# A change to a kernel

A Trainium2 kernel in raw Bass. Each change is traced through the code before it is run; then its result is given, and at the end why.

## The inputs

From the reference program:

~~~python
kernel_name = 'mk_flamingo_gated_d2_seqx_r4_0fbf85'
~~~

The reference program's inputs, by name, type and shape:

~~~text
x: float32 [4, 512, 256]
ctx_1024: float32 [4, 512, 256]
g_xattn: float32 [2]
g_ffn: float32 [2]
L0_xattn_Wq: float32 [256, 256]
L0_xattn_bq: float32 [256]
L0_xattn_Wk: float32 [256, 256]
L0_xattn_bk: float32 [256]
L0_xattn_Wv: float32 [256, 256]
L0_xattn_bv: float32 [256]
L0_xattn_Wo: float32 [256, 256]
L0_xattn_bo: float32 [256]
L0_ffn_W1: float32 [1024, 256]
L0_ffn_b1: float32 [1024]
L0_ffn_W2: float32 [256, 1024]
L0_ffn_b2: float32 [256]
L1_xattn_Wq: float32 [256, 256]
L1_xattn_Wk: float32 [256, 256]
L1_xattn_Wv: float32 [256, 256]
L1_ffn_W_router: float32 [256, 4]
L1_ffn_W1: float32 [4, 256, 1024]
L1_ffn_b1: float32 [4, 1024]
L1_ffn_Wo: float32 [1024, 256]
L1_ffn_bo: float32 [256]
L1_ffn_ln_gamma: float32 [256]
L1_ffn_ln_beta: float32 [256]
~~~

## The kernel

This version passes the check below. Parts that the changes do not touch are left out, as marked.

~~~python
from contextlib import ExitStack
import numpy as np
import concourse.bass as bass
from concourse import mybir
ALU = mybir.AluOpType
ACT = mybir.ActivationFunctionType
AX = mybir.AxisListType.X
F32 = mybir.dt.float32
F32R = mybir.dt.float32r
BF16 = mybir.dt.bfloat16
F16 = mybir.dt.float16
P = 128
B, S, D = 4, 512, 256
T = B * S // P
QT = S // P
H, DH = 16, 16
C = D // P
FF = 1024
FC = FF // P
E = 4
HG = 4
# ... lines 22 to 28 stand in the diff
HALF = P // 2
KS = 3 * DH
MP = 2
NB = 12
PAIRS = HG // 2 * QT
# ... lines 34 to 36 left out
UNITS = 4
PROBS = 6
# ... lines 39 to 46 left out
def constants():
# ... lines 48 to 52 left out
    last, inner = tile == QT - 1, (tile > 0) & (tile < QT - 1)
    slope = np.where(last, rate, -rate).astype(np.float32)
    turn = np.where(inner, np.float32(2.0) * rate, 0.0).astype(np.float32)
# ... lines 56 to 69 left out
HOT = 32 + E
PARTS = ("hi", "lo")
PRODUCTS = ((0, 0), (0, 1), (1, 0))
def gated_blocks_program(nc, a, out):
    with ExitStack() as ctx:
        def dram(name, shape, dt):
            return nc.dram_tensor(name, shape, dt, kind="Internal").ap()
        def sb(name, shape, dt=F32, scope=ctx):
            return scope.enter_context(nc.sbuf_tensor(name, shape, dt))
        planes_dram = {(l, s): dram(f"planes_{l}_{s}", [G, 2, DH, HG, S], F32) for l in range(2) for s in "qk"}
        x = sb("x", [P, T, D])
        xn = sb("xn", [P, T, D])
        ident = sb("ident_sb", [P, P])
# ... lines 83 to 102 left out
        with ExitStack() as pro:
            ctxT = sb("ctxT", [P, C, B * S], F32, pro)
            w_qkv = {s_: sb(f"w_{s_}", [P, C, D], F32, pro) for s_ in "qkv"}
            w_o = sb("w_o", [P, C, D], F32, pro)
            bias_v = sb("bias_v", [P, D], F32, pro)
            bias_o = sb("bias_o", [P, D], F32, pro)
            bias_2 = sb("bias_2", [P, D], F32, pro)
            tmp = sb("tmp", [P, 2, D], F32, pro)
            ones = sb("ones", [P, P], F32, pro)
            with ExitStack() as rows_:
                xT = sb("xT", [P, C, B * S], F32, rows_)
            with ExitStack() as rows_:
# ... lines 115 to 118 left out
        with ExitStack() as moe:
            w1_e_raw = sb("w1_e_raw", [P, E, C, FF], F32, moe)
            w_mo_raw = sb("w_mo_raw", [P, FC, D], F32, moe)
        x3_parts.append(sb("x3_lo", [P, C, S], F32R))
# ... lines 123 to 150 stand in the diff
            w1_q = sb("w1_q", [P, C, FF], F32R, ffn)
            w2_q = sb("w2_q", [P, FC, D], F32R, ffn)
        with ExitStack() as moe:
            w1_parts = [sb(f"w1_{h}", [P, E, C, FF], F32R, moe) for h in PARTS]
            w_mo_parts = [sb(f"w_mo_{h}", [P, FC, D], F32R, moe) for h in PARTS]
            b1_parts = sb("b1_parts", [P, FF], F32R, moe)
            select = sb("select", [P, E, P], F32R, moe)
            with ExitStack() as raw_:
                b1_raw = sb("b1_raw", [P, FF], F32, raw_)
            hid1_full = sb("hid1_full", [P, 2, S], F32, moe)
            hid1 = [sb(f"hid1_{h}", [P, FC, S], F32R, moe) for h in PARTS]
        ps = [ctx.enter_context(nc.psum_tensor(f"ps_a{i}", [P, S], F32)) for i in range(2)]
        pw = [ctx.enter_context(nc.psum_tensor(f"ps_wide{i}", [P, 2 * S], F32)) for i in range(2)]
        po = ctx.enter_context(nc.psum_tensor("ps_out", [P, S], F32))
        pm = ctx.enter_context(nc.psum_tensor("ps_misc", [P, S], F32))
        tiles_x = (ps[0], ps[1], pm)
        def wide(k):
            return pw[(k // 2) % 2][:, (k % 2) * S:(k % 2) * S + S]
# ... lines 169 to 176 stand in the diff
                sems[name] = ctx.enter_context(nc.semaphore(name))
            return sems[name]
        def wait(eng, s, v):
            if not isinstance(v, int) or v > 0:
# ... lines 181 to 187 left out
        def slot(g, c=0):
            return ((g & (RING - 1)) * 2 + c) * S
        def raw_items():
            for g in range(G + BEHIND + 2):
                for p in range(PAIRS):
                    if p == PAIRS // 2 and g >= BEHIND + 2:
                        yield ("out", g - BEHIND - 2)
                    if p == PAIRS // 2 and g == 1:
# ... lines 196 to 198 left out
        def score_items():
            for g in range(G):
                for n in range(QT * HG):
# ... lines 202 to 216 left out
        def made(l, s_, what, b, c):
            if l == 0:
                return sem(f"{what}0{s_}"), b * C + c + 1
            return sem(f"{what}1"), order_of(1, s_, b, c) + 1
        def planes_left(eng, l, n):
            for i in range(UNITS):
                wait(eng, sem(f"planes_kept{l}_{i}"), 2 * 16 * ((n - i + UNITS - 1) // UNITS))
        @block.sync
        def _(sp):
# ... lines 226 to 235 left out
            ):
                for dst, src in moves:
                    sp.dma_start(dst, src).then_inc(signal, 16)
            for b in range(1, B):
                for dst, src in (context_in(b), rows_in(b)):
                    sp.dma_start(dst, src).then_inc(sem(f"loaded_in{b}"), 16)
# ... lines 242 to 245 left out
            ):
                sp.dma_start(dst, src).then_inc(loaded_rest, 16)
            for l in range(2):
                planes_kept = [sem(f"planes_kept{l}_{i}") for i in range(UNITS)]
                def store_planes(s_, b):
                    for c in range(C):
                        u = order_of(l, s_, b, c)
                        sp.wait_ge(*made(l, s_, "planes_ready", b, c))
                        for i in range(2):
                            dst = planes_dram[l, s_][b * GB + 2 * c + i].rearrange("n d j t -> (d j) n t")
                            sp.dma_start(dst, planes[i * 64:(i + 1) * 64, u % UNITS].bitcast(F32)).then_inc(planes_kept[u % UNITS], 16)
                def load_stacks(g):
                    for s_, stack, blocks in (("q", stack_q, BLOCKS_Q), ("k", stack_k, BLOCKS_K)):
                        for block_, plane, n in blocks:
                            src = planes_dram[l, s_][g, plane:plane + n].rearrange("n d (c i) t -> (n d) i c t", i=2)
                            for i in range(2):
                                rows = slice(HALF * i + block_ * DH, HALF * i + (block_ + n) * DH)
                                sp.dma_start(stack[rows, slot(g):slot(g) + 2 * S].bitcast(F32).rearrange("r (c t) -> r c t", t=S), src[:, i]
                                             ).then_inc(sem(f"stack_loaded{l}_{g % RING}"), 16)
                def send_maximum(g):
                    sp.wait_ge(sem(f"max_kept{l}"), g + 1)
                    for i in range(2):
                        sp.dma_start(stack_q[HALF * i + KS:HALF * i + KS + MP, slot(g):slot(g) + 2 * S].bitcast(F32),
                                     max_rows[i * MP * PAIRS:(i + 1) * MP * PAIRS, g % 2, :].bitcast(F32)
                                     ).then_inc(sem(f"max_sent{l}_{g % 2}"), 16)
                if l == 0:
                    store_planes("k", 0)
                    store_planes("q", 0)
                    planes_left(sp, 0, 2 * C)
                    for g in range(RING):
                        load_stacks(g)
                    for b in range(1, B):
                        store_planes("k", b)
                        if b == B - 1:
                            send_maximum(0)
                        store_planes("q", b)
# ... lines 282 to 295 stand in the diff
                    for s_ in "kvq":
                        sp.dma_start(w_qkv[s_][:], part(a[f"L1_W{s_}"])).then_inc(sem("w_layer1"), 16)
                if l == 1:
                    sp.wait_ge(sem("vals_done1"), T // 2)
                    sp.dma_start(w1_e_raw[:], a["L1_W1"].rearrange("e (c p) n -> p e c n", p=P)).then_inc(sem("w_moe"), 16)
                    for dst, src in ((w_mo_raw[:], part(a["L1_Wo"])), (w_router[:], part(a["L1_Wr"])),
                                     (bias_mo[:], a["L1_bo"].partition_broadcast(P)),
                                     (gamma[:], a["gamma"].partition_broadcast(P)), (beta[:], a["beta"].partition_broadcast(P))):
                        sp.dma_start(dst, src).then_inc(sem("w_moe"), 16)
                for g in range(G):
                    if g + 1 < G:
                        send_maximum(g + 1)
                    if g + RING < G:
                        sp.wait_ge(sem(f"scores_done{l}"), (g + 1) * QT * HG)
                        load_stacks(g + RING)
                if l == 0:
                    sp.wait_ge(sem("normalised0"), G)
                    sp.dma_start(w1_raw[:], part(a["L0_W1"])).then_inc(sem("w_ffn0"), 16)
                    sp.dma_start(w2_raw[:], part(a["L0_W2"])).then_inc(sem("w_ffn0"), 16)
            sp.wait_ge(sem("b1_cleared"), 1)
            for row in (0, 32):
                sp.dma_start(b1_raw[row:row + E, :], a["L1_b1"]).then_inc(sem("b1_loaded"), 16)
            for b in range(B - 1):
                sp.wait_ge(sem("x_final"), b + 1)
                sp.dma_start(out[b * S:(b + 1) * S, :].rearrange("(q p) d -> p q d", p=P), x[:, b * QT:(b + 1) * QT, :]
                             ).then_inc(sem("stored"), 16)
            for t in range((B - 1) * QT, T):
                sp.wait_ge(sem("x_final"), B + t - (B - 1) * QT)
                sp.dma_start(out[t * P:(t + 1) * P, :], x[:, t, :]).then_inc(sem("stored"), 16)
            sp.wait_ge(sem("stored"), 16 * (B - 1 + QT))
        @block.tensor
        def _(pe):
            mm, tr = nc.tensor.matmul, nc.tensor.transpose
            def project(l, s_, b, c, src):
                if l == 0 and s_ == "q":
                    pe.wait_ge(*made(0, "k", "proj_high", b, c))
                elif l == 0:
                    if b > 0:
                        pe.wait_ge(*made(0, "q", "planes_ready", b - 1, c))
                elif b > 0:
                    pe.wait_ge(*made(1, s_, "proj_high" if s_ == "k" else "planes_ready", b - 1, c))
                for k in range(C):
                    last = mm(ps[c][:], w_qkv[s_][:, k, c * P:(c + 1) * P],
                              src[:, k, b * S:(b + 1) * S], start=(k == 0), stop=(k == C - 1))
                last.then_inc(made(l, s_, "proj_done", b, c)[0], 1)
            def values(l, v):
                if l == 1:
                    wait(pe, sem(f"vals_read{l}"), v - 3)
                for i in range(2):
                    t = 2 * v + i
                    for k in range(C):
# ... lines 347 to 363 stand in the diff
                    wait(pe, read, u - 3)
                    for i in range(QT):
                        last = tr(wide(u)[:, i * P:(i + 1) * P], xn[:, b * QT + i, c * P:(c + 1) * P], ident[:])
                    last.then_inc(sem(f"turned_{name}"), 1)
            def raw_free(l, item):
# ... lines 369 to 372 left out
                if past[0] == "pair":
                    pe.wait_ge(sem(f"max_done{l}"), past[1] * PAIRS + past[2] + 1)
# ... lines 375 to 378 left out
            def for_maximum(l, g, p, i, first):
                c, q = divmod(p, QT)
                if p == 0 and first:
                    pe.wait_ge(sem(f"stack_loaded{l}_{g % RING}"), 16 * LOADS * (g // RING + 1))
                if first:
                    raw_free(l, ("pair", g, p))
                at = slice(HALF * i, HALF * i + KS)
                mm(raw_slot(("pair", g, p))[:, i * S:(i + 1) * S], stack_q[at, slot(g, c) + q * P:slot(g, c) + (q + 1) * P],
                   stack_k[at, slot(g, c):slot(g, c) + S], start=True, stop=True).then_inc(sem(f"raw_done{l}"), 1)
            def first_maximum(l):
                raw_free(l, ("maximum", 0))
                pe.wait_ge(sem(f"max_split{l}"), 1)
                tr(raw_slot(("maximum", 0))[0:2 * MP * PAIRS, 0:P], max_cols[:].bitcast(F32).rearrange("p i n c -> p (i n c)"), ident[:]
                   ).then_inc(sem(f"max_turned{l}"), 1)
            def first_raws(l, n, count):
                for m in range(n, n + count):
                    g, p = divmod(m, PAIRS)
                    for i in (1, 0):
                        for_maximum(l, g, p, i, i == 1)
            def attention(l):
# ... lines 399 to 411 left out
                def turn_maximum(g):
                    score_free(("maximum", g))
                    pe.wait_ge(sem(f"max_split{l}"), g + 1)
                    tr(score_slot(("maximum", g))[0:2 * MP * PAIRS, 0:P],
                       max_cols[:].bitcast(F32).rearrange("p i n c -> p (i n c)"), ident[:]).then_inc(sem(f"max_turned{l}"), 1)
                def turn_out(g):
                    raw_free(l, ("out", g))
                    pe.wait_ge(sem(f"out_kept{l}"), g + 1)
                    for q in range(QT):
                        last = tr(raw_slot(("out", g))[:, q * P:(q + 1) * P], out_rows[:, g % 2, q * P:(q + 1) * P], ident[:])
                    last.then_inc(sem(f"out_turned{l}"), 1)
                def scores(g, k, c, i):
                    if k == 0 and c == 0 and i == 0:
                        pe.wait_ge(sem(f"max_sent{l}_{g % 2}"), 32 * (g // 2 + 1))
                    n = (g * QT + k) * HG + 2 * c + i
                    score_free(("tile", n))
                    at = slice(HALF * i, HALF * i + rows)
                    mm(score_slot(("tile", n))[:], stack_k[at, slot(g, c) + k * P:slot(g, c) + (k + 1) * P],
                       stack_q[at, slot(g, c):slot(g, c) + S], start=True, stop=True).then_inc(scores_done, 1)
                def weigh(n):
                    if n < 0:
                        return
                    g, k = divmod(n, QT)
# ... lines 435 to 440 stand in the diff
                pe.wait_ge(sem(f"rows_in{l}"), 16 * (N_ATT if l == 0 else 2))
                pe.wait_ge(sem(f"vals_read{l}"), T // 2)
                for g in range(G):
# ... lines 444 to 460 left out
                    turn_out(g)
            def turn_n0(b):
                pe.wait_ge(sem("normed0"), QT * (b + 1))
# ... lines 464 to 470 stand in the diff
                if b > 0:
                    pe.wait_ge(sem(f"loaded_in{b}"), 16 * N_IN)
                for c in range(C):
                    project(0, "k", b, c, ctxT)
                    if b > 1:
                        first_raws(0, 6 * b - 10 + c, 1)
                if b == 0:
                    pe.wait_ge(loaded_values, 16 * N_VALUES)
                for i in range(2):
                    wait(pe, sem("turned_read_n0"), (b - 1) * C + i + 1)
                    values(0, 2 * b + i)
                    if b > 1:
                        first_raws(0, 6 * b - 8 + i, 1)
                if b == B - 1:
                    first_maximum(0)
                turn_n0(b)
                pe.wait_ge(sem("turned_read_n0"), C * (b + 1))
                for c in range(C):
                    project(0, "q", b, c, xT)
                    if b > 0:
                        first_raws(0, 6 * b - 6 + c, 1)
            first_raws(0, 2 * PAIRS - 2, 2)
            for c in range(C):
                pe.wait_ge(*made(0, "q", "planes_ready", B - 1, c))
            attention(0)
            def turn_n1(b):
                pe.wait_ge(sem("normed1"), QT * (b + 1))
                turn("n1", b, sem("rows0_lo"))
            pe.wait_ge(sem("exp_done0"), QT * B * H)
            pe.wait_ge(sem("w_layer1"), 16 * 3)
            pe.wait_ge(sem("normalised0"), G)
            turn("att", 0, sem("turned_read_att"))
            for b in range(B):
                for c in range(C):
                    project(1, "k", b, c, ctxT)
# ... lines 506 to 508 left out
                for t in range(b * QT, (b + 1) * QT):
                    wait(pe, sem("oproj_tmp"), t - 1)
                    for k in range(C):
                        last = mm((po, pm)[t % 2][:, 0:D], xT[:, k, t * P:(t + 1) * P], w_o[:, k, :],
                                  start=(k == 0), stop=(k == C - 1))
                    last.then_inc(sem("oproj_done"), 1)
                wait(pe, sem("vals_read1"), 2 * b)
                if b < B - 1:
                    turn("att", b + 1, sem("turned_read_att"))
# ... lines 518 to 521 left out
                if b == 1:
                    pe.wait_ge(sem("oproj_tmp"), QT * (b + 1))
                    for w in range(2):
                        pe.wait_ge(sem("abs_sum"), w + 1)
                        mm(pm[:, D + w:D + w + 1], ones[:], quant[:, w:w + 1], start=True, stop=True
                           ).then_inc(sem("gamma_done"), 1)
# ... lines 528 to 533 stand in the diff
                                  start=(k == 0 and h == 0), stop=(k == C - 1 and h == 1))
                last.then_inc(sem("up0_done"), 1)
            def down0(b, q):
                t = b * QT + q
                if t == 0:
# ... lines 539 to 544 stand in the diff
                                  start=(f == 0 and h == 0), stop=(f == FC - 1 and h == 1))
                last.then_inc(sem("down0_done"), 1)
            pe.wait_ge(sem("vals_read1"), T // 2)
            pe.wait_ge(sem("w_quant"), 2)
            pe.wait_ge(sem("proj_high1"), B * C)
            for b in range(B):
                pe.wait_ge(sem("rows0_lo"), C * (b + 1))
                for f in range(FC):
                    up0(b, f)
                    if b > 0 and f % 2 == 1:
# ... lines 555 to 573 stand in the diff
                    pe.wait_ge(sem("normed3"), QT * (b + 1))
                    wait(pe, sem("masked_done"), 2 * E * b)
                    for c in range(C):
                        for i in range(QT):
                            last = tr(wide(c)[:, i * P:(i + 1) * P], xn[:, b * QT + i, c * P:(c + 1) * P], ident[:])
                        last.then_inc(sem("turned_n3"), 1)
                elif step == 1:
                    pe.wait_ge(sem("x3_ready"), C * (b + 1))
                    for q in range(QT):
                        for k in range(C):
                            last = mm(wide(2)[:, q * E:(q + 1) * E], x3[:, k, q * P:(q + 1) * P], w_router[:, k, :],
                                      start=(k == 0), stop=(k == C - 1))
                    last.then_inc(sem("logits_done"), 1)
                elif step == 2:
                    pe.wait_ge(sem("routed"), b + 1)
                    for q in range(QT):
                        last = tr(wide(3)[0:HOT, q * P:(q + 1) * P], onehot[:, q, :], ident[:])
                    last.then_inc(sem("hot_turned"), 1)
                else:
                    pe.wait_ge(sem("x3_low"), C * (b + 1))
                    pe.wait_ge(sem("hot_read"), b + 1)
                    for e in range(E):
                        mm(wide(e), select[0:E, e, :], onehotT[0:E, b % 2, :], start=True, stop=True).then_inc(sem("hot_spread"), 1)
            pe.wait_ge(sem("w_moe"), 16 * 6)
            pe.wait_ge(sem("exp_done1"), QT * B * H)
# ... lines 599 to 603 left out
            for b in range(B):
# ... lines 605 to 627 left out
                pe.wait_ge(sem("hid1_low"), (b + 1) * FC)
                for q in range(QT):
                    t = b * QT + q
                    wait(pe, sem("down1_read"), t - 1)
                    for f in range(FC):
                        for i, (r, w) in enumerate(PRODUCTS):
                            last = mm((po, pm)[t % 2][:, 0:D], hid1[r][:, f, q * P:(q + 1) * P], w_mo_parts[w][:, f, :],
                                      start=(f == 0 and i == 0), stop=(f == FC - 1 and i == 2))
                    last.then_inc(sem("down1_done"), 1)
        @block.scalar
        def _(act):
            do = nc.scalar.activation
            def unit_out(l, s_, b, c):
                query = s_ == "q"
                u = order_of(l, s_, b, c)
                act.wait_ge(*made(l, s_, "proj_done", b, c))
                wait(act, sem(f"planes_kept{l}_{u % UNITS}"), 2 * 16 * (u // UNITS))
                how = dict(func=ACT.Identity, bias=bias_qk[:, 0 if query else 1, c:c + 1]) if l == 0 else dict(func=ACT.Relu)
                if not query:
                    if b > 0:
                        act.wait_ge(*made(l, "k", "planes_ready", b - 1, c))
                    do(full[:, c, :], ps[c][:], **how)
                do(planes[:, u % UNITS, 0, :], ps[c][:], **how).then_inc(made(l, s_, "proj_high", b, c)[0], 1)
            def keep_values(pairs):
                for i in pairs:
# ... lines 653 to 670 stand in the diff
                if g >= 2:
                    act.wait_ge(sem(f"max_sent{l}_{g % 2}"), 32 * (g // 2))
                src = raw_slot(("maximum", 0)) if g == 0 else score_slot(("maximum", g))
                do(max_rows[0:n, g % 2, :], src[0:n, 0:P], ACT.Copy).then_inc(sem(f"max_kept{l}"), 1)
            def attention(l):
                scores_done, exp_done, pv_done = sem(f"scores_done{l}"), sem(f"exp_done{l}"), sem(f"pv_done{l}")
                def keep_out(g):
                    act.wait_ge(pv_done, QT * HG * (g + 1))
                    wait(act, sem(f"out_turned{l}"), g - 1)
                    do(out_rows[:, g % 2, :], po[:], ACT.Copy).then_inc(sem(f"out_kept{l}"), 1)
                def weights(g, k, j):
                    n = g * QT + k
                    act.wait_ge(scores_done, n * HG + j + 1)
# ... lines 684 to 690 stand in the diff
                            if k == 2 and j == 0 and g + 1 < G:
                                keep_maximum(l, g + 1)
                            weights(g, k, j)
# ... lines 694 to 697 left out
            for b in range(B):
                for c in range(C):
                    unit_out(0, "k", b, c)
                if b == B - 1:
                    keep_maximum(0, 0)
                turned_out("n0", b)
                for c in range(C):
                    unit_out(0, "q", b, c)
            act.wait_ge(loaded_rest, 16 * N_REST)
            do(gates[:], gates_raw[:], ACT.Tanh).then_inc(sem("gates"), 1)
            attention(0)
            act.wait_ge(sem("normalised0"), G)
            def rows0_high(b):
                act.wait_ge(sem("oproj_done"), T)
                wait(act, sem("up0_done"), (b - 1) * FC)
                for c in range(C):
                    act.wait_ge(sem("turned_n1"), b * C + c + 1)
                    do(xT_hi[:, b % 2, c, :], wide(b * C + c), ACT.Copy).then_inc(sem("rows0_hi"), 1)
            turned_out("att", 0)
            for b in range(B):
                for c in range(C):
                    unit_out(1, "k", b, c)
                if b < 2:
                    act.wait_ge(sem("w_ffn0"), 32)
                    wait(act, sem("abs_sum"), b)
                    do(w_abs[:], (w1_raw, w2_raw)[b][:].rearrange("p c n -> p (c n)"), ACT.Abs,
                       accum_out=quant[:, b:b + 1]).then_inc(sem("abs_sum"), 1)
                if b < B - 1:
                    turned_out("att", b + 1)
# ... lines 727 to 735 stand in the diff
                    wait(act, sem("hid0_low"), u - 3)
                    do(hid0_full[:, u % 4, :], ps[u % 2][:], ACT.Relu, bias=b1_cols[:, f:f + 1])
# ... lines 738 to 746 stand in the diff
                do(w1_parts[0][:, e], w1_e_raw[:, e], ACT.Copy).then_inc(sem("w1_high"), 1)
            act.wait_ge(sem("w_moe"), 16 * 6)
            act.wait_ge(sem("scores_done1"), QT * B * H)
# ... lines 750 to 752 left out
            def rows1(b):
                for c in range(C):
                    act.wait_ge(sem("turned_n3"), b * C + c + 1)
                    do(x3[:, c, :], wide(c), ACT.Copy).then_inc(sem("x3_ready"), 1)
                    do(x3_parts[0][:, c, :], wide(c), ACT.Copy).then_inc(sem("x3_high"), 1)
# ... lines 758 to 761 left out
            do(b1_parts[0:HOT, :], b1_raw[0:HOT, :], ACT.Copy).then_inc(sem("b1_high"), 1)
            do(w_mo_parts[0][:], w_mo_raw[:], ACT.Copy).then_inc(sem("w_mo_high"), 1)
            for b in range(B):
                wait(act, sem("down1_done"), QT * b)
                for f in range(FC):
                    u = b * FC + f
                    act.wait_ge(sem("up1_done"), u + 1)
                    wait(act, sem("hid1_low"), u - 1)
                    do(hid1_full[:, u % 2, :], ps[u % 2][:], ACT.Gelu)
                    do(hid1[0][:, f, :], ps[u % 2][:], ACT.Gelu).then_inc(sem("hid1_high"), 1)
# ... lines 772 to 774 left out
        def _(pool):
# ... lines 776 to 778 left out
            def roots(n, b, q=None):
                pool.wait_ge(sem("var_ready"), n * B + b + (q or 0) + 1)
                ts = slice(b * QT, (b + 1) * QT) if q is None else slice(b * QT + q, b * QT + q + 1)
                v.tensor_tensor(root[:, ts], var_eps[:, ts], minus_half[:, ts], ALU.pow).then_inc(sem("root_ready"), 1)
            def keys_low(l, b):
                for c in range(C):
                    pool.wait_ge(*made(l, "k", "proj_high", b, c))
                    v.tensor_tensor(planes[:, order_of(l, "k", b, c) % UNITS, 1, :], full[:, c, :],
                                    planes[:, order_of(l, "k", b, c) % UNITS, 0, :], ALU.subtract
                                    ).then_inc(made(l, "k", "planes_ready", b, c)[0], 1)
# ... lines 789 to 793 left out
            def split_maximum(l, g):
                max_neg_ready, max_high = sem(f"max_neg{l}"), sem(f"max_high{l}")
                pool.wait_ge(sem(f"max_done{l}"), PAIRS * (g + 1))
# ... lines 797 to 804 left out
            def attention(l):
                def fix(n):
                    k = n % QT
                    pool.wait_ge(sem("exp_done0"), HG * (n + 1))
# ... lines 809 to 819 left out
                if l == 1:
                    for b in range(B - 1):
                        roots(3, b)
            for b in range(B):
                roots(0, b)
                normal0(b)
                keys_low(0, b)
                if b == 0:
                    for i in range(2):
                        pool.dma_start(stack_q[HALF * i + KS + MP:HALF * i + KS + MP + NB, :].rearrange("r (n t) -> r n t", t=S),
                                       a["rows_q"].unsqueeze(1).broadcast_to([NB, RING * 2, S])).then_inc(sem("rows_in0"), 16)
                        pool.dma_start(stack_k[HALF * i + KS:HALF * i + KS + MP + NB, :].rearrange("r (n t) -> r n t", t=S),
                                       a["rows_k"].unsqueeze(1).broadcast_to([MP + NB, RING * 2, S])).then_inc(sem("rows_in0"), 16)
            split_maximum(0, 0)
            pool.wait_ge(loaded_rest, 16 * N_REST)
            attention(0)
# ... lines 836 to 842 stand in the diff
                    pool.wait_ge(sem("hid0_high"), u + 1)
                    v.tensor_tensor(hid0[b % 2, "lo"][:, f, :], hid0_full[:, u % 4, :], hid0[b % 2, "hi"][:, f, :], ALU.subtract
                                    ).then_inc(sem("hid0_low"), 1)
# ... lines 846 to 857 stand in the diff
                pool.wait_ge(sem("w1_high"), i + 1)
                v.tensor_tensor(w1_parts[1][:, e], w1_e_raw[:, e], w1_parts[0][:, e], ALU.subtract).then_inc(sem("w1_low"), 1)
            pool.wait_ge(sem("w_mo_high"), 1)
            v.tensor_tensor(w_mo_parts[1][:], w_mo_raw[:], w_mo_parts[0][:], ALU.subtract).then_inc(sem("w_mo_low"), 1)
            roots(3, B - 1)
            for b in range(B):
                for f in range(FC):
                    u = b * FC + f
# ... lines 866 to 868 left out
                    if b > 0 and f == 3:
                        roots(4, b - 1)
            for q in range(QT):
                roots(4, B - 1, q)
        @block.vector
        def _(dve):
# ... lines 875 to 905 left out
            def query_low(l, b, c):
                dve.wait_ge(*made(l, "q", "proj_high", b, c))
                low = dict(scalar=bias_qk[:, 0, c:c + 1], op0=ALU.add) if l == 0 else dict(scalar=0.0, op0=ALU.max)
                hi_lo = planes[:, order_of(l, "q", b, c) % UNITS]
                v.scalar_tensor_tensor(out=hi_lo[:, 1, :], in0=ps[c][:], in1=hi_lo[:, 0, :], op1=ALU.subtract, **low
                                       ).then_inc(made(l, "q", "planes_ready", b, c)[0], 1)
# ... lines 912 to 922 left out
            def maximum(l, g, p):
                dve.wait_ge(sem(f"raw_done{l}"), 2 * (g * PAIRS + p + 1))
# ... lines 925 to 928 left out
            def first_maxima(l, n, count):
                for m in range(n, n + count):
                    maximum(l, *divmod(m, PAIRS))
            def attention(l):
                def normalise(g):
# ... lines 934 to 937 left out
                    v.reciprocal(recip[:], o[:, :, :, DH]).then_inc(sem(f"recip{l}"), 1)
                    dve.wait_ge(sem(f"recip{l}"), g + 1)
# ... lines 940 to 951 left out
            def thresholds():
                dve.wait_ge(sem("gamma_done"), 2)
                v.tensor_scalar(quant[:, 2:4], pm[:, D:D + 2], 1.0 / (D * FF), 1e-5, ALU.mult, ALU.add).then_inc(sem("q_step"), 1)
# ... lines 955 to 957 left out
            def quantise(w):
                dve.wait_ge(sem("q_step"), 3)
                raw, q = ((w1_raw, w1_q), (w2_raw, w2_q))[w]
                v.tensor_scalar(q[:], raw[:], quant[:, 6 + w:7 + w], None, ALU.is_lt).then_inc(sem("w_quant"), 1)
                dve.wait_ge(sem("w_quant"), 2 * w + 1)
                v.scalar_tensor_tensor(out=q[:], in0=raw[:], scalar=quant[:, 4 + w:5 + w], in1=q[:],
                                       op0=ALU.is_gt, op1=ALU.subtract).then_inc(sem("w_quant"), 1)
            def add_gated(step, t, bias, gate):
                dve.wait_ge(sem(f"{step}_done"), t + 1)
                v.tensor_tensor(tmp[:, t % 2, :], (po, pm)[t % 2][:, 0:D], bias, ALU.add).then_inc(sem(f"{step}_tmp"), 1)
# ... lines 968 to 971 left out
            v.memset(vals[:, :, :, DH:VW], 1.0).then_inc(sem("dve_const"), 1)
# ... lines 973 to 978 left out
            for b in range(B):
                if b > 1:
                    first_maxima(0, 6 * b - 10, 2)
# ... lines 982 to 984 left out
                for i in range(2):
                    values0(2 * b + i)
                    if b > 1:
                        first_maxima(0, 6 * b - 8 + i, 1)
                if b < B - 1:
                    refine(0, b + 1)
                for c in range(C):
                    query_low(0, b, c)
# ... lines 993 to 998 stand in the diff
            def rows0_low(b):
                wait(dve, sem("up0_done"), (b - 1) * FC)
                for c in range(C):
                    u = b * C + c
                    dve.wait_ge(sem("rows0_hi"), u + 1)
                    v.tensor_tensor(xT_lo[:, b % 2, c, :], wide(u), xT_hi[:, b % 2, c, :], ALU.subtract
# ... lines 1005 to 1020 left out
                dve.wait_ge(sem("down0_added"), QT * (b + 1))
                variance(2, b, x, 1e-5)
            def normal2(b):
                dve.wait_ge(sem("turned_n1"), C * (b + 1))
# ... lines 1025 to 1044 stand in the diff
                dve.wait_ge(sem("logits_done"), b + 1)
                v.tensor_copy(logits[:], wide(2)[:, 0:QT * E].rearrange("p (t e) -> p t e", e=E)).then_inc(sem("logits_read"), 1)
                dve.wait_ge(sem("logits_read"), b + 1)
# ... lines 1048 to 1063 left out
                v.tensor_copy(onehotT[0:HOT, b % 2, :], wide(3)[0:HOT, :]).then_inc(sem("hot_read"), 1)
            def rows_low(b):
                for c in range(C):
                    dve.wait_ge(sem("x3_high"), b * C + c + 1)
                    v.tensor_tensor(x3_parts[1][:, c, :], wide(c), x3_parts[0][:, c, :], ALU.subtract).then_inc(sem("x3_low"), 1)
            def mask(b, h, e):
                if e == 0 and h == 0:
                    wait(dve, sem("up1_done"), FC * b)
# ... lines 1072 to 1077 left out
            def residual(t):
                dve.wait_ge(sem("down1_done"), t + 1)
                v.tensor_tensor(xn[:, t, :], (po, pm)[t % 2][:, 0:D], xn[:, t, :], ALU.add).then_inc(sem("down1_read"), 1)
                dve.wait_ge(sem("down1_read"), t + 1)
                v.tensor_tensor(xn[:, t, :], xn[:, t, :], bias_mo[:], ALU.add).then_inc(sem("biased_out"), 1)
            def finish(b, q=None):
# ... lines 1084 to 1087 left out
                for i, (by, op) in enumerate(((gamma, ALU.mult), (beta, ALU.add))):
                    v.tensor_tensor(rows, rows, by[:].unsqueeze(1).broadcast_to([P, len(ts), D]), op).then_inc(sem("scaled"), 1)
# ... lines 1090 to 1104 left out
            for e in range(E):
                v.tensor_copy(select[0:E, e, :], ident[0:E, e:e + 1].broadcast_to([E, P])).then_inc(sem("select_ready"), 1)
# ... lines 1107 to 1177 left out
~~~

## The check

Each version is built for the chip and then run in the instruction-level simulator with its race detector on. The run must end, and the outputs must be finite and agree with the reference within bounds. A version can fail by a data race, a semaphore race, a deadlock, NaN or inf, wrong values, a read of memory that it has not written, or a refusal by the build. The simulator fills memory that was never written with NaN and refuses most reads of bytes that still belong to an earlier tile. The race detector takes semaphore waits and drains, with what follows from them, as order. Queue order serves between TensorE's matmuls and transposes, except in the row-tile case below; on another engine it does not order a compute instruction's write after an earlier compute instruction's read, whatever the distance. It also counts as data races, when nothing orders them, two engines on one PSUM bank and 32-partition quadrant, reads included; two matmuls from different row tiles of one tiling mode into one bank and quadrant; and two Pool instructions in which different Q7 cores both read or both write the same 16 partitions, the cores being counted from each operand's start partition. A wait on an engine's compute instruction covers its earlier compute instructions. Most reads of SBUF or PSUM bytes last written under another tensor's name are refused, padding included.

## Change 1, to the kernel above

~~~diff
--- before.py
+++ after.py
@@ -22,7 +22,7 @@
 G = B * H // HG
 GB = H // HG
 RING = 4
-VW = 2 * DH
+VW = DH + 1
 BLOCKS_Q = ((0, 0, 2), (2, 0, 1))
 BLOCKS_K = ((0, 0, 1), (1, 0, 2))
 LOADS = 2 * (len(BLOCKS_Q) + len(BLOCKS_K))
@@ -123,28 +123,30 @@
         onehotT = sb("onehotT", [P, 2, S], F32R)
         masked = [sb(f"masked_{h}", [P, E, C, S], F32R) for h in PARTS]
         with ExitStack() as att:
+            stack_q = sb("stack_q", [P, RING * 2 * S], F32R, att)
+            stack_k = sb("stack_k", [P, RING * 2 * S], F32R, att)
+            with ExitStack() as s1:
+                full = sb("full", [P, 2, S], F32, s1)
+            probs = [sb(f"probs{i}", [P, HG, S], F32, att) for i in range(PROBS)]
             fixes = sb("fixes_sb", [P, 2, P], F32, att)
+            recip = sb("recip", [P, QT, HG], F32, att)
+            out_rows = sb("out_rows", [P, 2, S], F32, att)
+            sb("gap_att", [P, 752], F32, att)
+            vals = sb("vals", [P, QT, B * H, VW], F32, att)
+            planes = sb("planes", [P, UNITS, 2, S], F32R, att)
             row_max = sb("row_max", [P, 2, 2, PAIRS], F32, att)
             max_neg = sb("max_neg", [P, 2, PAIRS], F32, att)
             max_cols = sb("max_cols", [P, 2, MP, PAIRS], F32R, att)
             max_rows = sb("max_rows", [P, 2, P], F32R, att)
-            recip = sb("recip", [P, QT, HG], F32, att)
-            out_rows = sb("out_rows", [P, 2, S], F32, att)
-            stack_q = sb("stack_q", [P, RING * 2 * S], F32R, att)
-            stack_k = sb("stack_k", [P, RING * 2 * S], F32R, att)
-            with ExitStack() as s1:
-                full = sb("full", [P, 2, S], F32, s1)
-                planes = sb("planes", [P, UNITS, 2, S], F32R, s1)
-            probs = [sb(f"probs{i}", [P, HG, S], F32, att) for i in range(PROBS)]
-            spare = sb("spare", [P, 1024], F32, att)
-            vals = sb("vals", [P, QT, B * H, VW], F32, att)
         with ExitStack() as ffn:
-            with ExitStack() as raw_:
-                w1_raw = sb("w1_raw", [P, C, FF], F32, raw_)
-                w2_raw = sb("w2_raw", [P, FC, D], F32, raw_)
-                w_abs = sb("w_abs", [P, C * FF], F32, raw_)
             hid0 = {}
-            for slot_ in (1, 0):
+            for slot_ in range(2):
+                if slot_ == 1:
+                    with ExitStack() as raw_:
+                        sb("gap_full", [P, 2, S], F32, raw_)
+                        w1_raw = sb("w1_raw", [P, C, FF], F32, raw_)
+                        w2_raw = sb("w2_raw", [P, FC, D], F32, raw_)
+                        w_abs = sb("w_abs", [P, C * FF], F32, raw_)
                 for h in PARTS:
                     hid0[slot_, h] = sb(f"hid0_{h}{slot_}", [P, FC, S], F32R, ffn)
             hid0_full = sb("hid0_full", [P, 4, S], F32, ffn)
@@ -169,8 +171,6 @@
         spare_banks = (po, pm)
         def vals_bank(l, v):
             return spare_banks[v % 2][:] if l == 0 else wide(v)
-        def query_bank(l, u):
-            return spare_banks[u % 2][:] if l == 0 else wide(u)
         sems = {}
         def sem(name):
             if name not in sems:
@@ -282,14 +282,17 @@
                 else:
                     for b in range(B):
                         store_planes("k", b)
-                    for b in range(B):
-                        store_planes("q", b)
-                        if b == 0:
-                            sp.wait_ge(sem("down0_done"), T)
-                            planes_left(sp, l, (B + b + 1) * C)
-                            for g in range(RING):
-                                load_stacks(g)
+                    store_planes("q", 0)
+                    sp.wait_ge(sem("down0_done"), (B - 1) * QT)
+                    planes_left(sp, 1, (B + 1) * C)
+                    for g in range(RING - 2):
+                        load_stacks(g)
+                    store_planes("q", 1)
+                    for g in range(RING - 2, RING):
+                        load_stacks(g)
+                    store_planes("q", 2)
                     send_maximum(0)
+                    store_planes("q", 3)
                 planes_left(sp, l, 2 * B * C)
                 if l == 0:
                     sp.wait_ge(sem("vals_done0"), T // 2)
@@ -347,17 +350,22 @@
                         last = mm(vals_bank(l, v)[:, i * D:(i + 1) * D], ctxT[:, k, t * P:(t + 1) * P], w_qkv["v"][:, k, :],
                                   start=(k == 0), stop=(k == C - 1))
                 last.then_inc(sem(f"vals_done{l}"), 1)
-            def turn_project(between):
-                for b in range(B + 1):
-                    if b < B:
-                        pe.wait_ge(sem("normed2"), QT * (b + 1))
-                        turn("n2", b, sem("turned_read_n2"))
-                    if b == 0:
-                        between()
-                    else:
-                        pe.wait_ge(sem("turned_read_n2"), C * b)
-                        for c in range(C):
-                            project(1, "q", b - 1, c, xT)
+            def queries1(b, first=None):
+                pe.wait_ge(sem("normed2"), QT * (b + 1))
+                for c in range(C):
+                    pe.wait_ge(sem("down0_tmp"), min(b + 2, B) * QT - C + c + 1)
+                    if b == B - 1:
+                        pe.wait_ge(sem("turned_read_n2"), (b - 1) * C + c + 1)
+                    for i in range(QT):
+                        last = tr(spare_banks[c][:, i * P:(i + 1) * P], xn[:, b * QT + i, c * P:(c + 1) * P], ident[:])
+                    last.then_inc(sem("turned_n2"), 1)
+                pe.wait_ge(sem("turned_read_n2"), C * (b + 1))
+                for c in range(C):
+                    if b < 2:
+                        pe.wait_ge(sem("hid0_high"), (b + 3) * FC - C + c + 1)
+                    project(1, "q", b, c, ctxT)
+                    if first:
+                        first_raws(1, first[c], first[c + 1] - first[c])
             def turn(name, b, read):
                 for c in range(C):
                     u = b * C + c
@@ -435,6 +443,8 @@
                     pe.wait_ge(probs_ready, n + 1 if l == 0 else HG * (n + 1))
                     if k == 0:
                         wait(pe, sem(f"out_kept{l}"), g)
+                    if n == 0:
+                        pe.wait_ge(sem("out_cleared"), l + 1)
                     for j in range(HG):
                         mm(po[32 * j:32 * j + VW, :], vals[:, k, g * HG + j, :], probs[n % PROBS][:, j, :],
                            start=(k == 0), stop=(k == QT - 1)).then_inc(sem(f"pv_done{l}"), 1)
@@ -464,7 +474,7 @@
                 for c in range(C):
                     pe.wait_ge(sem("vals_read0"), 2 * b + c + 1)
                     for i in range(QT):
-                        last = tr(query_bank(0, c)[:, i * P:(i + 1) * P], xn[:, b * QT + i, c * P:(c + 1) * P], ident[:])
+                        last = tr(spare_banks[c][:, i * P:(i + 1) * P], xn[:, b * QT + i, c * P:(c + 1) * P], ident[:])
                     last.then_inc(sem("turned_n0"), 1)
             pe.wait_ge(loaded_keys, 16 * N_KEYS)
             for b in range(B):
@@ -528,6 +538,8 @@
             def up0(b, f):
                 u = b * FC + f
                 wait(pe, sem("hid0_high"), u - 1)
+                if b == B - 1 and f < C:
+                    pe.wait_ge(*made(1, "q", "planes_ready", 0, f))
                 for k in range(C):
                     for h, rows in enumerate((xT_hi, xT_lo)):
                         last = mm(ps[u % 2][:], w1_q[:, k, f * P:(f + 1) * P], rows[:, b % 2, k, :],
@@ -539,6 +551,8 @@
                     pe.wait_ge(sem("w_quant"), 4)
                 pe.wait_ge(sem("hid0_low"), (b + 1) * FC)
                 wait(pe, sem("down0_tmp"), t - 1)
+                if b >= 2:
+                    pe.wait_ge(sem("turned_read_n2"), (b - 2) * C + t % 2 + 1)
                 for f in range(FC):
                     for h, rows in enumerate(PARTS):
                         last = mm((po, pm)[t % 2][:, 0:D], hid0[b % 2, rows][:, f, q * P:(q + 1) * P], w2_q[:, f, :],
@@ -555,19 +569,17 @@
                         down0(b - 1, f // 2)
                     if f == 3 and b < B - 1:
                         turn_n1(b + 1)
-            def last_block():
-                for q in range(QT):
-                    down0(B - 1, q)
-                pe.wait_ge(sem("hid0_high"), B * FC)
-            turn_project(last_block)
-            pe.wait_ge(sem("planes_ready1"), 2 * B * C)
-            for g in range(2):
-                if g == 1:
-                    first_raws(1, PAIRS, PAIRS // 2)
-                    first_maximum(1)
-                    first_raws(1, PAIRS + PAIRS // 2, PAIRS // 2)
-                else:
-                    first_raws(1, 0, PAIRS)
+                if b >= 2:
+                    queries1(b - 2)
+            for q in range(QT):
+                down0(B - 1, q)
+                if q > 0:
+                    first_raws(1, q * (q - 1) // 2, q)
+            queries1(2, (6, 8, 12))
+            first_maximum(1)
+            queries1(3, (12, 13, 16))
+            for c in range(C):
+                pe.wait_ge(*made(1, "q", "planes_ready", B - 1, c))
             attention(1)
             def prepare(b, step):
                 if step == 0:
@@ -653,18 +665,17 @@
                     act.wait_ge(sem("vals_done1"), i + 1)
                     do(vals_pair(i), vals_bank(1, i).rearrange("p (n h d) -> p n h d", n=2, d=DH), ACT.Relu
                        ).then_inc(sem("vals_read1"), 1)
-            def queries_out():
-                for b in range(B + 1):
-                    if b < B:
-                        turned_out("n2", b)
-                    if b > 0:
-                        for c in range(C):
-                            unit_out(1, "q", b - 1, c)
+            def queries_out(b):
+                for c in range(C):
+                    act.wait_ge(sem("turned_n2"), b * C + c + 1)
+                    do(ctxT[:, c, b * S:(b + 1) * S], spare_banks[c][:], ACT.Copy).then_inc(sem("turned_read_n2"), 1)
+                for c in range(C):
+                    unit_out(1, "q", b, c)
             def turned_out(name, b):
                 for c in range(C):
                     u = b * C + c
                     act.wait_ge(sem(f"turned_{name}"), u + 1)
-                    do(xT[:, c, b * S:(b + 1) * S], query_bank(0 if name == "n0" else 1, u), ACT.Copy).then_inc(sem(f"turned_read_{name}"), 1)
+                    do(xT[:, c, b * S:(b + 1) * S], spare_banks[c][:] if name == "n0" else wide(u), ACT.Copy).then_inc(sem(f"turned_read_{name}"), 1)
             def keep_maximum(l, g):
                 n = 2 * MP * PAIRS
                 act.wait_ge(sem(f"max_turned{l}"), g + 1)
@@ -684,7 +695,7 @@
                     if j == 0 and n >= PROBS:
                         act.wait_ge(pv_done, HG * (n - PROBS + 1))
                     do(probs[n % PROBS][:, j, :], score_slot(("tile", n * HG + j))[:], ACT.Exp, scale=0.25).then_inc(exp_done, 1)
-                planes_left(act, l, 2 * B * C)
+                act.wait_ge(*made(l, "k", "planes_ready", B - 1, C - 1))
                 for g in range(G):
                     for k in range(QT):
                         for j in range(HG):
@@ -727,9 +738,11 @@
                 else:
                     rows0_high(0)
                 keep_values((2 * b, 2 * b + 1))
-            planes_left(act, 1, B * C)
             for b in range(B):
                 wait(act, sem("down0_done"), QT * (b - 1))
+                if b == 1:
+                    act.wait_ge(sem("w_quant"), 4)
+                    act.wait_ge(*made(1, "k", "planes_ready", B - 1, C - 1))
                 for f in range(FC):
                     u = b * FC + f
                     act.wait_ge(sem("up0_done"), u + 1)
@@ -738,9 +751,11 @@
                     do(hid0[b % 2, "hi"][:, f, :], ps[u % 2][:], ACT.Relu, bias=b1_cols[:, f:f + 1]).then_inc(sem("hid0_high"), 1)
                     if f == 3 and b < B - 1:
                         rows0_high(b + 1)
-            act.wait_ge(sem("down0_done"), QT * (B - 1))
-            queries_out()
+                if b >= 2:
+                    queries_out(b - 2)
+            queries_out(2)
             keep_maximum(1, 0)
+            queries_out(3)
             act.wait_ge(sem("down0_done"), T)
             attention(1)
             def weights_high(e):
@@ -836,7 +851,6 @@
             for b in range(B):
                 keys_low(1, b)
                 roots(1, b)
-            planes_left(pool, 1, B * C)
             for b in range(B):
                 for f in range(FC):
                     u = b * FC + f
@@ -846,12 +860,12 @@
                     if b >= 2 and f == 1:
                         roots(2, b - 2)
             roots(2, B - 2)
-            roots(2, B - 1)
-            pool.wait_ge(sem("down0_done"), T)
+            pool.wait_ge(sem("down0_done"), (B - 1) * QT)
             for i in range(2):
                 pool.dma_start(stack_k[HALF * i + KS:HALF * i + KS + MP, :].rearrange("r (n t) -> r n t", t=S),
                                a["rows_k"][0:MP].unsqueeze(1).broadcast_to([MP, RING * 2, S])).then_inc(sem("rows_in1"), 16)
             split_maximum(1, 0)
+            roots(2, B - 1)
             attention(1)
             pool.wait_ge(sem("normalised1"), G)
             for i, e in enumerate(LOWS_POOL):
@@ -993,6 +1007,8 @@
                     if b > 0:
                         first_maxima(0, 6 * b - 6 + c, 1)
             first_maxima(0, 2 * PAIRS - 2, 2)
+            dve.wait_ge(sem("turned_read_n0"), B * C)
+            v.memset(po[:], 0.0).then_inc(sem("out_cleared"), 1)
             dve.wait_ge(loaded_rest, 16 * N_REST)
             attention(0)
             dve.wait_ge(sem("gates"), 1)
@@ -1025,20 +1041,30 @@
                 normal(2, b, x)
             rows0_low(1)
             for b in range(B):
+                if b >= 2:
+                    for c in range(C):
+                        query_low(1, b - 2, c)
                 for q in range(QT):
                     add_gated("down0", b * QT + q, bias_2[:], 2)
+                    if b == B - 1 and q > 0:
+                        first_maxima(1, q * (q - 1) // 2, q)
                     if q == 1:
                         if b > 0:
                             normal2(b - 1)
                         if b + 2 < B:
                             rows0_low(b + 2)
                 variance2(b)
-            for b in range(B):
-                if b == 1:
-                    normal2(B - 1)
-                for c in range(C):
-                    query_low(1, b, c)
-            first_maxima(1, 0, 2 * PAIRS)
+            query_low(1, 2, 0)
+            first_maxima(1, 6, 2)
+            query_low(1, 2, 1)
+            first_maxima(1, 8, 4)
+            normal2(B - 1)
+            query_low(1, 3, 0)
+            first_maxima(1, 12, 1)
+            query_low(1, 3, 1)
+            first_maxima(1, 13, 3)
+            dve.wait_ge(sem("turned_read_n2"), B * C)
+            v.memset(po[:], 0.0).then_inc(sem("out_cleared"), 1)
             attention(1)
             def route(b):
                 rt, k = sem("route_step"), 4 * b
~~~

### Trace

1. The hunks, in order.
 - VW goes from 32 to 17, so vals is [P, QT, 64, 17] and PV matmuls write 17 partitions of `po`.
 - The SBUF layout of att and ffn is redone: a 752-word gap, `planes` moved into att, w1_raw/w2_raw/w_abs moved between hid0 slot 0 and slot 1.
 - `query_bank` is removed.
 - sync: layer 1 stack loads start earlier, interleaved with q stores.
 - PE: `queries1` replaces `turn_project`; n2 turns go to po/pm and into ctxT; `out_cleared` wait added.
 - up0/down0 get extra waits.
 - ACT: `queries_out(b)` and new waits. Pool: planes_left removed, rows_k DMA earlier. DVE: memset of `po`, reordered query_low and maxima.

2. Layout in words per partition, from the start of att. stack_q 4096 (0–4096), stack_k 4096–8192, full 8192–9216 scoped s1. After s1 closes, probs reuse 8192: six of 2048, to 20480. fixes 256 to 20736, recip 16 to 20752, out_rows 1024 to 21776, gap 752 to 22528, vals 4·64·17 = 4352 to 26880, planes 4·2·512 = 4096 to 30976, row_max 32, max_neg 16, max_cols 32, max_rows 256 to 31312.
 ffn: hid0 hi0 0–4096, lo0 4096–8192, then gap_full 8192–9216, w1_raw 9216–11264, w2_raw 11264–13312, w_abs 13312–15360. hid0 hi1 8192–12288, lo1 12288–16384, hid0_full 2048 to 18432, w1_q 2048 to 20480, w2_q 2048 to 22528. The end meets the start of vals exactly, so the ffn buffers avoid vals and planes.

3. Who must be finished before hid0 slot 0 is written? It overlays stack_q and stack_k of layer 0. ACT waits `normalised0` before; scores are complete. hid0_full at 16384–18432 overlays probs; PV done by normalised0. w1_q and w2_q overlay probs 4–5, fixes, recip, out_rows. quantise is gated by q_step, long after normalised0 and the turns of out_rows. This closes.

4. hid0 slot 1 is over `full` (8192–9216) and raw weights. ACT at b == 1 waits `w_quant` 4 and the last layer 1 key `planes_ready`. For `full`, the key low on Pool is the reader. w_abs is ACT's own output; the write of hid0 follows w_quant, whose chain contains abs_sum. Closes. hid0 lo1 is written by Pool after hid0_high, transitively later.

5. Stack loads into 0–8192, for layer 1: they overwrite hid0 slot 0, readers down0 for b=0 and b=2. `sp.wait_ge(sem("down0_done"), (B - 1) * QT)` = 12 means down0 through t=11, b=2 complete. The writers hi (ACT) and lo (Pool) precede through hid0_low. Batch 3 uses slot 1. Closes. Ring slots 0,1 need groups g=0,1, which lie in batch 0 (GB = 16//4 = 4, so g 0..3 are all batch 0). RING=4 loads thus need only q of batch 0 and k of batch 0. `planes_left(sp, 1, (B+1)*C)` = 10 units: all k (8) and q batch 0 (2). order_of(1) must be k first then q; stated by the store order. Closes.

6. Do the loads meet residents under the same name? stack bytes under tile names: rows_k and rows_q in layer 1. rows_in1 reloads only the MP rows of stack_k; the other rows, 48+2 to 64 of each half, must hold rows_q and the NB constants. hid0 covers all 128 partitions of those bytes. `rows_in0` wrote rows_q at KS+MP onwards and rows_k at KS. After hid0 slot 0 overwrites both stacks, what restores the NB rows? In layer 1, `scores` uses `at = slice(HALF * i, HALF * i + rows)` where `rows` is left out; the layer 1 wait is 16*2 against N_ATT, and only stack_k MP rows are reloaded. With rows = KS + MP for layer 1, the NB bias rows are unused. The same two DMAs existed before, so layer 1 evidently needs only MP rows. The definition itself is unprinted.

7. The rows_k DMA is issued after `down0_done` 12, on Pool after hid0_low of b=3. It writes stack_k rows 48–49 and 112–113, disjoint from loads at rows 0–47 and 64–111. Readers of hid0 lo0 are done. Closes.

8. probs for layer 1 overlay hid0 slot 1 and hid0_full, w1_q, w2_q. ACT waits `down0_done` T before attention(1). Pool's hid0_full reads precede down0. Closes. The `fixes` buffer is layer 0. recip and out_rows overlay w2_q (20480–22528); normalise and keep_out follow probs. Closes.

9. Is planes free early? Layer 1 planes no longer share bytes with hid0, so removed `planes_left` waits are not needed for bytes. unit_out waits `planes_kept` of the slot: u // 4 rounds. For q batch 0, u = 8, waits 64 on slot 0; stores proceed independently on SP. SP gets past k stores, then q 0. Before that SP waits nothing new. send order: store q1 needs planes_ready of q1, produced at b=3 end of up0; fine.

10. PE order: at b=2 after the up0 loop, queries1(0): normed2 ≥ 4. DVE's normal2(0) runs in b=1, q=1 iteration, needing down0 t=5, issued by PE during b=2 f=3. `down0_tmp` ≥ min(2,4)*4-2+c+1 = 7, 8: t=6, 7, the last reads of po and pm. Issued at f=5 and 7. Good. Bank pick: c=0 po follows t=6 even; c=1 pm follows t=7. Good.
 queries1(1) at b=3: normed2 8; down0_tmp 11, 12. DVE in b=2 at the top does query_low(1,0,c), needing proj_high of q0, from PE queries1(0) at end of b=2 — before PE's down0(2) in b=3. Then up0(3, f<2) waits planes_ready q0 f: DVE query_low. DVE reaches it after b=1's add_gated, variance2(1). No cycle. rows0_low(3) is done at b=1, q=1: waits up0_done (3-1)*8=16 and rows0_hi from ACT at b=2, f==3. At DVE b=1 q=1, after down0 t=5, PE b=2 f=3; ACT's rows0_high(3) waits turned_n1, from turn_n1(3) at PE b=2, f=3 after down0. Its normed1 is earlier. Fine; then PE continues f=4.., ACT f=3 then rows. DVE waits rows0_hi while PE down0(t=6) at f=5 waits down0_tmp 5. Fine. turn uses wide, not ps.

11. project(1,q,b) in ps[c]: waits hid0_high (b+3)*8-1+c: b=0 gives 23, 24, the last ps users of b=2. Also made proj/planes_ready b-1. up0(3,f) then waits planes_ready. queries1(1): hid0_high 31, 32. Then queries1(2) uses planes_ready of b=1 via project: DVE query_low(1,1) at top of b=3, before down0 t=12. PE down0(3, q) then. Good.
 ctxT as destination: ACT writes ctxT columns of batch b; the last earlier readers of ctxT are k and v projections of layer 1. Does ctxT live in `pro`, disjoint from moe buffers? w1_e_raw is a sibling in moe: its bytes are pro's. SP loads w1_e_raw after `vals_done1` ≥ 8, whose position formerly assumed ctxT dead after values.

12. moe opens at the same base as pro? The pro scope closes, `x3` and `x3_hi` take 2048 words, then moe opens `w1_e_raw` [P,4,2,1024] = 8192 words above them. ctxT is 2·2048 = 4096 words at pro's base, w_q etc. after. SP order: the w1_e_raw load stands after all q stores in layer 1: `store_planes("q", 3)`, `planes_left(sp, l, 2*B*C)` precede it. All q projections complete by then, and bias_2, tmp? Bytes: ctxT 4096, w_qkv 3·512 to 5632, w_o 512 to 6144, bias_v, bias_o, bias_2 768 to 6912, tmp 512 to 7424, ones 128 to 7552, xT above. down0's tmp readers: normed2 of batch 3 precedes q3. Closes. xT_hi/lo seem at xT's place; up0 complete.

13. First maxima. PE: after down0(3,q): first_raws(1, q(q-1)/2, q): q=1:0; q=2:1,2; q=3:3,4,5. DVE same after add_gated. Which banks do raws use? `raw_slot` is unprinted; pairs use 2·S wide, hence pw. The stale user of pw is turn_n1's wide, read by rows0_low, complete by b=3. In layer 0 raws ran with ps, po and pm busy, supporting pw. DVE at b=3, q=1: add_gated t=13, first_maxima(0,1), then normal2(2). PE: down0 q=2 waits down0_tmp t-1=13; satisfied. Raws need stack_loaded g=0: SP after down0_done 12 and q0 stores. PE first_raw 0 waits this; no dependence on later PE. Pairs per g: HG//2*QT = 8. Pair 8 is g=1, in slot 1, loaded. raw pairs 6,7 and 8–11, then 12, 13–15.
 queries1(2): down0_tmp min(4,4)*4-2+c+1=15, 16. normed2 12: normal2(2) at b=3 q=1. PE project(c=0), raws 6,7; project c=1, raws 8–11. DVE: query_low(2,0), maxima 6,2, query_low(2,1), maxima 8,4. Matches. 

14. first_maximum(1): transposes after max_split 1, which waits max_done 8 (pairs 0–7). It writes raw_slot, ACT keep_maximum between queries_out(2) and (3). Pool order: roots(2,B-1) after split_maximum(1,0); DVE's normal2(3) follows maxima through 11, so no cycle. raw_free sequence in raw_items places the maximum midway ("p == PAIRS//2 and g == 1"), i.e. after pair 11; matches raws to 12. queries1(3): normed2 16; `turned_read_n2` ≥ 5+c: bank free. SP send_maximum(0) after store q 2 waits max_kept; q3 store follows. Stores q3 units u=14,15 need slots of u=10,11 (q1), stored earlier. ACT does keep_maximum before queries_out(3). No cycle.

15. `po` memset: DVE waits turned_read_n2 8, so ACT's reads and PE transposes are done; then pv n=0 waits out_cleared l+1. Layer 0: wait turned_read_n0 8; values0 readers come before it by PE ordering. In layer 0, does anything else use po before PV? The pm/po values: vals_read0 precedes the n0 turns. Closes. Is the memset needed: keep_out reads all 128 partitions, with rows 17–31 of each quadrant unwritten by PV; memset covers them. PV start=True clears bits, not data; the data stays zero. Does normalise depend on width? `o[:, :, :, DH]` is index 16; out rows still 32·j wide. The o definition is unprinted; if it used VW for the 32 stride it would be at fault. With VW previously 32, a view such as `rearrange(... d=VW)` would break, but `32 * j` in the printed matmul suggests literals.

16. vals remains across layers; `v.memset(vals[:, :, :, DH:VW], 1.0)` now writes one column, legal. Layer 1 keep_values write to vals during the ffn phase, disjoint from ffn bytes as step 2 shows. PV operand [128, 17] stationary f32 and output base 32·j: M = 17 in a 32-column tile, legal. j=3 at partition 96, as before.

17. A name check: stack_q and stack_k bytes previously written under hid0 and read under those names in rows 0–49 of each half, all rewritten: loads, max_sent, rows_k. max_rows, max_cols and planes keep their bytes. max_cols must be written wholly: split_maximum does so. row_max region now follows planes at 30976; masked etc. sit earlier and do not overlap.
 SBUF total: att's extent is 31312 words against the earlier att of about 256+32+16+32+256+16+1024+8192+12288+1024+8192 = 31328, so no growth.

18. Weighing. The riskiest new access is the stack load over hid0 slot 0 while batch 3 is in flight, closed by `sp.wait_ge(sem("down0_done"), (B - 1) * QT)`. Remaining doubt lies in the unprinted raw_slot, score_slot and normalise views. The printed lines forecast a pass.

Verdict before the run: it passes the check (chance of passing: 77 in 100).

### Result

The version passed the check. It also gave the right result on a Trainium2 chip.

## Why change 1 passed

A near version read memory that it had not written, or went out of bounds:

~~~text
RuntimeError: Attempt to read data for sbuf tensor vals (id: 63) accessed memory that's potentially conflicting with
  - w2_q (line 78, 
~~~

From that version to this one:

~~~diff
--- before.py
+++ after.py
@@ -132,5 +132,5 @@
             recip = sb("recip", [P, QT, HG], F32, att)
             out_rows = sb("out_rows", [P, 2, S], F32, att)
-            sb("gap_att", [P, 704], F32, att)
+            sb("gap_att", [P, 752], F32, att)
             vals = sb("vals", [P, QT, B * H, VW], F32, att)
             planes = sb("planes", [P, UNITS, 2, S], F32R, att)
~~~

The new layout could most easily break where `vals` begins. Counted in 4-byte words from the start of `att`: the stacks end at 8192, the six `probs` at 20480, `fixes` at 20736, `recip` at 20752 and `out_rows` at 21776. The 752-word `gap_att` puts `vals` at 22528. In `ffn`, hid0 ends at 16384, `hid0_full` at 18432, `w1_q` at 20480 and `w2_q` at 22528. The two meet without sharing a byte.

The near version's 704-word gap starts `vals` at 22480, 48 words (192 bytes per partition) inside `w2_q`. The message names that pair: a read of `vals` meeting bytes that conflict with `w2_q`. Those words hold heads 0 and 1 of `vals[:, 0]` and 14 words of head 2. `keep_values` fills `vals` for layer 1 while `quantise` writes `w2_q`, and the ones column `DH:VW` is set by the printed memset, which `w2_q` would overwrite.

The deciding rule comes from the check and the message: most reads of bytes last written under another tensor's name are refused. The addresses come from the code. On a chip the overlap would likely spoil one tensor or the other; that was not run. The passing version gave the right result on a chip.

The trace in hindsight. Step 2 decided it: it put the end of `w2_q` and the start of `vals` at 22528. Step 18 ranked the stack load as riskier.

Step 3's "w1_q and w2_q overlay probs 4–5" is false: `w1_q` (18432–20480) covers `probs5` alone, `hid0_full` covers `probs4`, and `w2_q` covers `fixes`, `recip`, `out_rows` and the gap. Step 8's "hid0_full, w1_q, w2_q" is false for `w2_q`, which starts where `probs` ends, 20480. Step 6's "48+2 to 64" runs two rows too far: `NB` is 12, so `rows_in0` fills rows 50–61 of each half there. None of these changes the finding.

Steps 5, 6, 13, 14, 15 and 17 rested on left-out lines: `order_of`, `rows`, `raw_slot`, `raw_free`, the view `o` and the split of `max_cols`. The pass settles those doubts for the checked run.

To carry over. When a layout change lets a long-lived tensor sit beside buffers of another scope by means of a gap, add up both scopes in words and compare the start of the one with the end of the other.
